# A change to a kernel

A Trainium2 kernel in raw Bass. Each change is traced through the code before it is run; then its result is given, and at the end why.

## The inputs

From the reference program:

~~~python
kernel_name = 'mk_gnn_preln_d4_gnn_r32_41b06c'
~~~

The reference program's inputs, by name, type and shape:

~~~text
x: float32 [3125, 96]
src: int32 [103125]
dst: int32 [103125]
edge_attr_64: float32 [103125, 64]
edge_weight: float32 [103125]
L1_gnn_W_e: float32 [256, 96]
L1_gnn_b_e: float32 [96]
L1_gnn_W_n: float32 [256, 96]
L1_gnn_b_n: float32 [96]
L2_gnn_W1: float32 [96, 96]
L2_gnn_b1: float32 [96]
L2_gnn_W2: float32 [96, 96]
L2_gnn_b2: float32 [96]
L2_gnn_gn1_w: float32 [96]
L2_gnn_gn1_b: float32 [96]
L2_gnn_gn1_a: float32 [96]
L2_gnn_gn2_w: float32 [96]
L2_gnn_gn2_b: float32 [96]
L2_gnn_gn2_a: float32 [96]
L3_gnn_W1: float32 [96, 96]
L3_gnn_b1: float32 [96]
L3_gnn_W2: float32 [96, 96]
L3_gnn_b2: float32 [96]
~~~

## The kernel

This version passes the check below. Parts that the changes do not touch are left out, as marked.

~~~python
from contextlib import ExitStack
import concourse.bass as bass
from concourse import mybir
F32, F16, BF16 = mybir.dt.float32, mybir.dt.float16, mybir.dt.bfloat16
I32, I16 = mybir.dt.int32, mybir.dt.int16
ALU = mybir.AluOpType
ACT = mybir.ActivationFunctionType
AX = mybir.AxisListType
P = 128
N, D, E, DE = 3125, 96, 103125, 64
NT = -(-N // P)
NP = NT * P
# ... lines 13 to 28 left out
NS = 135
LONG = 4
NL = -(-NS // LONG)
# ... lines 32 to 52 left out
LOSCALE = 2048.0
HSCALE = 4096.0
NORM_MAX, LN_MAX = 56.0, 9.75
FIRST = 6
# ... lines 57 to 66 left out
    def sem(self, name):
        return self.ctx.enter_context(self.nc.semaphore(f"{self.stage}_{name}"))
class Chain:
    def __init__(self, eng, sem):
        self.eng, self.sem, self.n = eng, sem, 0
# ... lines 72 to 77 left out
        self.eng, self.sem, self.n = eng, sem, 0
# ... lines 79 to 84 left out
def edge_ranges(nc, src_cols, dst_cols, dst_rows, w_cols, tab_d, tabs_d, base_d, row_d, pair_d, key, smod, weight, unscale, CT):
    with ExitStack() as ctx:
# ... lines 87 to 111 left out
        scale = m.sb("scale", [P, 1], I32)
# ... lines 113 to 121 left out
        stepI = m.sb("stepI", [P, NL, 2, LONG], I16)
# ... lines 123 to 173 left out
        def _(act):
            def twice(a, column):
                nc.scalar.activation(pair[:, a, :, :], column.unsqueeze(2).to_broadcast([P, ETK, 2]), ACT.Copy).then_inc(s_part, 1)
            act.wait_ge(s_scale, 1)
            nc.scalar.activation(weight[:, :], weight[:, :], ACT.Copy, scale=scale[:, :].bitcast(F32)).then_inc(s_scaled, 1)
# ... lines 179 to 197 left out
        def _(dve):
# ... lines 199 to 230 left out
            do(nc.vector.tensor_scalar(scale[:, :], bits[:, :], -1.0, float(2 * BIAS + WTOP), ALU.mult, ALU.add))
            do(nc.vector.tensor_scalar(scale[:, :], scale[:, :], MANTISSA, None, ALU.logical_shift_left))
# ... lines 233 to 276 left out
def build_matrices(nc, tab_d, pair_d, key, smod, weight, CT, indeg, spare, later, C_d, W_d):
    NCOL = 3
    HALF = WC // 2
    with ExitStack() as ctx:
# ... lines 281 to 304 left out
        tp = m.ps("tp", [P, 4, 8, P], F16)
# ... lines 306 to 377 left out
        def _(sp):
# ... lines 379 to 386 left out
            def store(j, b):
# ... lines 388 to 400 left out
                sp.dma_start(C_d[bass.ds(j, 1), :, :].rearrange("o p c -> p (o c)"),
# ... lines 402 to 478 left out
        def _(pe):
# ... lines 480 to 507 left out
            def turn(j, b, g):
# ... lines 509 to 512 left out
                for k in range(first, end):
                    mm = pe.transpose(tp[:, g, k - first, :],
# ... lines 515 to 546 left out
        def _(act):
            act.preload_act_table(ACT.Copy)
            def turned(j, g):
                first, end = TG[g]
                act.wait_ge(s_tp, j * len(TG) + g + 1)
                nc.scalar.activation(CT[:, bass.ds(j, 1), first * P:end * P],
                                     tp[:, g, 0:end - first, :].rearrange("p k d -> p (k d)").unsqueeze(1), ACT.Copy,
                                     accum_out=indeg[:, bass.ds(j * len(TG) + g, 1)]).then_inc(s_ct, 1)
            def node_tile(j, b, before):
                act.wait_ge(s_cst[b], (j - b) * 8 + 1)
                for u in range(0, WPT, 2):
                    act.wait_ge(s_built, j * WPT + u + 2 + 2 * GW)
                    both = slice(u % 4, u % 4 + 2)
                    nc.scalar.activation(Cblk[:, b, :, u * WIN:(u + 2) * WIN].rearrange("p k (w d) -> p w k d", w=2),
                                         win[:, both, 0:WC].rearrange("p w (d k) -> p w k d", d=WIN),
                                         ACT.Copy, scale=0.5).then_inc(s_evac, 2)
                    r, done = WSLOT[u // 2], WSLOT[:u // 2].count(WSLOT[u // 2])
                    act.wait_ge(s_wst[r], j * (16 * WSLOT.count(r)) + 16 * done + 1)
                    nc.scalar.activation(Wtwo[r].rearrange("p (w c) -> p w c", w=2), win[:, both, WC:2 * WC],
                                         ACT.Copy).then_inc(s_evac, 2)
                    if before and u % GW == 2:
                        turned(j - 1, u // GW)
# ... lines 569 to 573 left out
            for g in range(len(TG)):
                turned(NT - 1, g)
def propagate(nc, x_in, x, CT, indeg, src_cols, We, be, Wn, bn, ident, first, P_d, Q_d):
# ... lines 577 to 580 left out
    with ExitStack() as ctx:
# ... lines 582 to 604 left out
        tp = m.ps("tp", [P, 512])
# ... lines 606 to 616 left out
        s_pr = m.sem("term_products_done")
# ... lines 618 to 658 left out
        def _(dve):
# ... lines 660 to 662 left out
            def centre(q):
                t = slice(5 * q, 5 * q + 5)
                dve.wait_ge(s_x[min(q, 1)], 64 if q else 16)
                do(nc.vector.tensor_reduce(mean[:, t], x[:, t, :], AX.X, ALU.add))
                do(nc.vector.tensor_scalar(mean[:, t], mean[:, t], 1.0 / D, None, ALU.mult))
                nc.vector.tensor_tensor(h[:, t, :], x[:, t, :], mean[:, t].unsqueeze(2).to_broadcast([P, 5, D]),
                                        ALU.subtract).then_inc(s_xc, 1)
            def variance(q):
                t = slice(5 * q, 5 * q + 5)
                dve.wait_ge(s_xq, q + 1)
                do(nc.vector.tensor_reduce(var[:, t], g[:, t, :], AX.X, ALU.add))
                nc.vector.tensor_scalar(var[:, t], var[:, t], 1.0 / D, LN_EPS, ALU.mult, ALU.add).then_inc(s_var, 1)
# ... lines 675 to 688 left out
            centre(0)
# ... lines 690 to 694 left out
            centre(1)
            variance(0)
            for q in range(5):
                if q + 2 < 5:
                    centre(q + 2)
                first_values(q)
                if q + 1 < 5:
                    variance(q + 1)
# ... lines 703 to 719 left out
            def normal(q):
                t = slice(5 * q, 5 * q + 5)
                dve.wait_ge(s_root, 7 + q)
                do(nc.vector.reciprocal(rstd[:, t], rstd[:, t]))
                do(nc.vector.scalar_tensor_tensor(g[:, t, :], g[:, t, :], 0.0, rstd[:, t].unsqueeze(2).to_broadcast([P, 5, D]),
                                                  ALU.max, ALU.mult))
                dve.sem_inc(s_h, 1)
# ... lines 727 to 729 left out
            def last_step():
                for k in range(STEPS):
# ... lines 732 to 735 left out
                    if k % 5 == 0 and 0 < k < NT:
                        normal(k // 5 - 1)
                    if k == NT + 1:
                        normal(4)
# ... lines 740 to 778 left out
        def _(act):
# ... lines 780 to 790 left out
            def first_high(q):
                t = slice(5 * q, 5 * q + 5)
                act.wait_ge(s_new, q + 1)
                nc.scalar.activation(U[:, 0, t, 0, :], h[:, t, :], ACT.Copy)
                nc.scalar.activation(g[:, t, :], h[:, t, :], ACT.Copy, scale=ALPHA).then_inc(s_hi, 1)
            def first_low(q):
                t = slice(5 * q, 5 * q + 5)
                act.wait_ge(s_d, q + 1)
                nc.scalar.activation(U[:, 0, t, 1, :], h[:, t, :], ACT.Copy, scale=LOSCALE).then_inc(s_u, 5)
# ... lines 800 to 809 left out
            def low(k, n):
                act.wait_ge(s_acc, n + k + 1)
                if n == 0:
                    nc.scalar.activation(dr[:, k:k + 1], acc[:, k % RING, D2:D2 + 1], ACT.Sqrt, scale=2.0)
                nc.scalar.activation(lo[:, k % RING, :], acc[:, k % RING, D:2 * D], ACT.Copy,
                                     scale=1.0 / LOSCALE).then_inc(s_lo, 1)
# ... lines 816 to 819 left out
            def last_step():
                for k in range(STEPS):
# ... lines 822 to 826 left out
                    if 0 <= t < NT:
                        act.wait_ge(s_tp, t + 1)
                        nc.scalar.activation(hT[:, t % 2, :], tp[0:D, 0:P], ACT.Copy).then_inc(s_hT, 1)
                    t = k - PROD
                    if 0 <= t < NT:
                        act.wait_ge(s_pr, t + 1)
                        if t % 5 == 0 and t >= 10:
                            act.wait_ge(s_pst[t // 5 % 2], t // 10 * 16)
                        nc.scalar.activation(Pn[t // 5 % 2][:, t % 5, :], prod[:, t % 2, 0:D2], ACT.Copy).then_inc(s_P, 1)
                    if k == NT + 1:
                        deviation(4)
            def step(nxt, n):
                for k in range(NT + 1):
                    if k < NT:
                        low(k, n)
                        act.wait_ge(s_new, n + k + 6)
                        nc.scalar.activation(U[:, nxt, k, 0, :], v[:, k % RING, :], ACT.Copy).then_inc(s_hi, 1)
                    if k >= 1:
                        act.wait_ge(s_d, n + k + 5)
                        nc.scalar.activation(U[:, nxt, k - 1, 1, :], d[:, (k - 1) % RING, :], ACT.Copy,
                                             scale=LOSCALE).then_inc(s_u, 1)
# ... lines 848 to 853 left out
        def _(pe):
# ... lines 855 to 883 left out
            def last_step(cur):
                for k in range(NT + PROD):
# ... lines 886 to 888 left out
                    if 0 <= t < NT:
# ... lines 890 to 892 left out
                        pe.transpose(tp[0:D, 0:P], g[:, t, :], ident[:, :]).then_inc(s_tp, 1)
                    t = k - PROD
                    if 0 <= t < NT:
# ... lines 896 to 900 left out
                        pe.matmul(prod[:, t % 2, 0:2 * D2], hT[:, t % 2, :],
                                  Wt[:, :, :].rearrange("p s f -> p (s f)"), start=True, stop=True).then_inc(s_pr, 1)
# ... lines 903 to 909 left out
def gated_edges(nc, src_cols, dst_cols, w_cols, attr, We, Wn, tabs_d, base_d, row_d, P_d, Q_d, ident, first_srcs, x, wdeg, C_d, C_first):
    D2 = 2 * D
    DK = DE + QW
    DG = D + 2
    with ExitStack() as ctx:
        m = Scope(nc, ctx, "layer1")
        aggT = m.sb("aggT", [DG, NP], F32)
        dstF = m.sb("dstF", [P, TS], F32)
        dstI = m.sb("dstI", [P, TS], I32)
        near = m.sb("near", [P, TS + 2 * SE], F32)
        ew = m.sb("ew", [P, TS + 2 * SE], F32)
        srcs = m.sb("srcs", [P, TS], I32)
        tab = m.sb("tab", [1, NL, 2 * LONG], I16)
        base = m.sb("base", [P, NS], F32)
        offs = m.sb("offs", [P, NS], F32)
        slots = m.sb("slots", [P, QW], F32)
        strides = m.sb("strides", [P, NP // QW + 1], F32)
        place = m.sb("place", [P, 1], F32)
        count = m.sb("count", [P, NT], F32)
        left = m.sb("left", [DK, LONG, SE * P], F32)
        right = m.sb("right", [DK, LONG, D2], F32)
        leftx = m.sb("leftx", [DK, SE * P], F32)
        rightx = m.sb("rightx", [DK, D2], F32)
        rows = m.sb("rows", [DK, LONG, SE * P], I16)
        R = m.sb("R", [P, LONG, SE, D2], F32)
        hot = m.sb("hot", [P, 2, SE, QW], F32)
        hotx = m.sb("hotx", [P, SE, QW], F32)
        nearx = m.sb("nearx", [P, SE], F32)
        offx = m.sb("offx", [DK, 1], F32)
        z = m.sb("z", [P, 2, SE, D2], F32)
        y = m.sb("y", [P, 2, SE, D2], F32)
        G = m.sb("G", [P, 2, SE, DG], F32)
        zp = [m.ps(f"zp{h}", [P, SE, 256]) for h in range(2)]
        turn = [zp[h][:, :, :].rearrange("p (b u) f -> p b (u f)", u=2) for h in range(2)]
        sums_of = m.ps("acc", [P, 512])
        acc = [sums_of[:, h * QW:(h + 1) * QW] for h in range(2)]
        gate = m.ps("gate", [P, 512])[:, 0:5 * D].rearrange("p (u f) -> p u f", f=D)
        s_tab = m.sem("step_table_loaded")
        s_srcs = m.sem("sources_loaded")
        s_dst = m.sem("targets_loaded")
        s_wa = m.sem("weights_loaded")
        s_c = m.sem("iotas_made")
        s_init = m.sem("buffers_set")
        s_pair = [m.sem(f"two_steps_loaded{j}") for j in range(2)]
        s_R = [m.sem(f"source_terms_gathered{i}") for i in range(LONG)]
        s_taken = m.sem("waits_taken")
        s_hT = m.sem("turned_onehots_made")
        s_z = m.sem("z_summed")
        s_add = m.sem("z_out")
        s_abs = m.sem("magnitudes_made")
        s_e = m.sem("exponentials_made")
        s_l = m.sem("logarithms_made")
        s_ms = m.sem("gate_log_and_message_made")
        s_g = m.sem("gates_made")
        s_G = m.sem("gated_messages_made")
        s_seg = m.sem("step_aggregated")
        s_acc = m.sem("sums_accumulated")
        s_xoff = m.sem("more_targets_offset")
        s_xT = m.sem("more_turned_onehots_made")
        s_xQ = m.sem("more_target_terms_loaded")
        s_xz = m.sem("more_target_terms_added")
        s_xnear = m.sem("more_slots_made")
        s_xhot = m.sem("more_onehots_made")
        s_xseg = m.sem("more_aggregated")
        s_xacc = m.sem("more_accumulated")
        s_whole = m.sem("more_sums_whole")
        s_turn = m.sem("sums_turned")
        s_v = m.sem("dve_chain")
        block = ctx.enter_context(nc.Block())
        why = "edge_ranges bounds the tables"
        def step_base(eng, reg):
            return nc.s_assert_within(eng.snap(reg), 0, N - 1, skip_runtime_bounds_check_because=why)
        def step_ranges(eng, reg):
            return nc.s_assert_within(eng.snap(reg), 1, NP // QW, skip_runtime_bounds_check_because=why)
        def four_steps(eng, bases, counts, turn):
            eng.load(bases + counts, tab[0:1, bass.ds(turn, 1), :])
        def keep_three(eng, past, regs):
            for a, b in zip(past, regs[LONG - 3:]):
                eng.reg_mov(a, b)
        def tiles(s):
            return TAIL if isinstance(s, int) and s == NS - 1 else SE
        def past(b, v):
            return nc.s_assert_within(b + v * QW, 0, N - 1, skip_runtime_bounds_check_because=why)
        @block.sync
        def _(sp):
            bases = [sp.alloc_register(f"sp_base{r}") for r in range(LONG)]
            counts = [sp.alloc_register(f"sp_ranges{r}") for r in range(LONG)]
            held_bases = [sp.alloc_register(f"sp_held_base{r}") for r in range(2)]
            held_counts = [sp.alloc_register(f"sp_held_ranges{r}") for r in range(2)]
            more = sp.alloc_register("sp_more")
            sp.reg_mov(more, 0)
            sp.dma_start(tab[:, :, :], tabs_d).then_inc(s_tab, 16)
            sp.dma_start(srcs[:, :], src_cols[:, 0:TS]).then_inc(s_srcs, 16)
            sp.dma_start(base[:, :], base_d).then_inc(s_dst, 16)
            sp.dma_start(dstI[:, :], dst_cols[:, 0:TS]).then_inc(s_dst, 16)
            for i in range(LONG):
                sp.dma_start(right[0:DE, i, 0:D], We[2 * D:, :]).then_inc(s_wa, 16)
                sp.dma_start(right[0:DE, i, D:], Wn[2 * D:, :]).then_inc(s_wa, 16)
            sp.dma_start(ew[:, 2 * SE:], w_cols[:, 0:TS]).then_inc(s_wa, 16)
            sp.wait_ge(s_tab, 16)
            def loads(j, s):
                two = slice(2 * j, 2 * j + 2)
                edges = bass.ds(s * (SE * P), 2 * SE * P)
                sp.wait_ge(s_z, s + 2)
                sp.sem_inc(s_taken, 1)
                sp.dma_start(rows[DE:DK, two, :].rearrange("p i e -> p (i e)"),
                             row_d[:, edges].to_broadcast([QW, 2 * SE * P])).then_inc(s_pair[j], 16)
                sp.dma_start(left[0:DE, two, :].rearrange("p i e -> p (i e)"), attr[:, edges]).then_inc(s_pair[j], 16)
                for i in range(2 * j, 2 * j + 2):
                    sp.dma_start(right[DE:DK, i, :], Q_d[bass.ds(step_base(sp, bases[i]), QW), :]).then_inc(s_pair[j], 16)
            def more_loads(base, count):
                b = step_base(sp, base)
                n = step_ranges(sp, count)
                with sp.If(n > 1):
                    with sp.Fori(1, n, 1) as v:
                        sp.wait_ge(s_xz, sp.snap(more) + 1)
                        sp.sem_inc(s_taken, 1)
                        sp.reg_add(more, more, 1)
# ... lines 1028 to 1033 stand in the diff
                    more_loads(bases[i], counts[i])
                for i in range(2):
                    sp.reg_mov(held_bases[i], bases[2 + i])
                    sp.reg_mov(held_counts[i], counts[2 + i])
                four_steps(sp, bases, counts, four + 1)
                loads(0, four * LONG + 4)
# ... lines 1040 to 1047 stand in the diff
        @block.gpsimd
        def _(pool):
            small = dict(allow_small_or_imprecise_dtypes=True)
            nc.gpsimd.iota(place[:, :], pattern=[[0, 1]], base=-DE, channel_multiplier=1, **small).then_inc(s_c, 1)
            nc.gpsimd.iota(slots[:, :], pattern=[[1, QW]], base=0, channel_multiplier=0, **small).then_inc(s_c, 1)
            nc.gpsimd.iota(strides[:, :], pattern=[[QW, NP // QW + 1]], base=0, channel_multiplier=0, **small).then_inc(s_c, 1)
            for s in range(NS):
                i = s % LONG
                if s == 1:
                    pool.wait_ge(s_srcs, 16)
                if s >= LONG - 1:
                    pool.wait_ge(s_ms, s)
                for u in range(tiles(s)):
                    at_u = first_srcs[:, u:u + 1] if s == 0 else srcs[:, s * SE + u:s * SE + u + 1]
                    nc.gpsimd.indirect_dma_start(
                        R[:, i, u, :], None, P_d,
                        bass.IndirectOffsetOnAxis(ap=at_u, axis=0)).then_inc(s_R[i], 16)
        @block.vector
        def _(dve):
            do = Chain(dve, s_v)
            bases = [dve.alloc_register(f"dve_base{r}") for r in range(LONG)]
            counts = [dve.alloc_register(f"dve_ranges{r}") for r in range(LONG)]
            past_bases = [dve.alloc_register(f"dve_past_base{r}") for r in range(3)]
            past_counts = [dve.alloc_register(f"dve_past_ranges{r}") for r in range(3)]
            more_t = dve.alloc_register("dve_more_turned")
            more_a = dve.alloc_register("dve_more_summed")
            dve.reg_mov(more_t, 0)
            dve.reg_mov(more_a, 0)
            def turned(i, s, turn):
                if i % 2 == 0:
                    dve.wait_ge(s_pair[i // 2], turn * 64 + 64)
                nc.vector.tensor_scalar(left[DE:DK, i, :], rows[DE:DK, i, :], offs[DE:DK, bass.ds(s, 1)], None,
                                        ALU.is_equal).then_inc(s_hT, 1)
            def more_turned(i, s, count):
                n = step_ranges(dve, count)
                with dve.If(n > 1):
                    with dve.Fori(1, n, 1) as v:
                        dve.wait_ge(s_xz, dve.snap(more_t) + 1)
                        dve.reg_add(more_t, more_t, 1)
                        nc.vector.tensor_tensor(offx[DE:DK, :], offs[DE:DK, bass.ds(s, 1)], strides[DE:DK, bass.ds(v, 1)],
# ... lines 1088 to 1143 left out
            def step(i, s, turn, last):
# ... lines 1145 to 1158 left out
                if not last:
                    turned((i + 2) % LONG, s + 2, turn + i // 2)
# ... lines 1161 to 1175 left out
            dve.wait_ge(s_wa, 144)
# ... lines 1177 to 1180 left out
            turned(0, 0, 0)
            turned(1, 1, 0)
# ... lines 1183 to 1208 left out
        def _(act):
# ... lines 1210 to 1224 left out
            def softplus(h, s):
                act.wait_ge(s_abs, s + 1)
                n = tiles(s)
                nc.scalar.activation(y[:, h, 0:n, :], y[:, h, 0:n, :], ACT.Exp, scale=-1.0).then_inc(s_e, 1)
# ... lines 1229 to 1242 left out
        def _(pe):
# ... lines 1244 to 1254 left out
            pe.wait_ge(s_wa, 144)
# ... lines 1256 to 1324 left out
def turn_plan():
    slots, turned, out = {}, 0, 0
    for n in range(FIRST, NT):
        for half in range(2):
            ready = 0 if n == FIRST and half == 0 else max(FIRST - 1, n - 2 + half)
            outs = [out] if out < turned and (n, half) != (FIRST + 1, 0) else []
            turn = turned if turned <= ready else None
            slots[n, half] = outs, turn
            out += len(outs)
            turned += turn is not None
    return slots, out
def residual_gcn(nc, x, ident, C_d, C_first, layers):
    slots, last = turn_plan()
    halves = (range(0, NT // 2), range(NT // 2, NT))
    with ExitStack() as ctx:
        m = Scope(nc, ctx, "layer2")
        C = m.sb("C", [P, NT - FIRST, NT, P], F16)
# ... lines 1342 to 1360 left out
        acc = m.ps("acc", [P, FIRST, 512])
        tp = m.ps("tp", [P, 512])
        pr = m.ps("pr", [P, 512])
        first_mean, tot = pr[:, D:2 * D], acc[:, 1, 0:2 * D]
        NL = len(layers)
        PARAMS = 16 * (5 * NL + 2)
        s_par = m.sem("parameters_loaded")
        CG = [(j, min(j + 5, NT)) for j in range(FIRST, NT, 5)]
# ... lines 1369 to 1382 left out
        s_pr = m.sem("products_done")
# ... lines 1384 to 1390 left out
        def piece(q):
            return slice(5 * q, 5 * q + 5)
        @block.sync
        def _(sp):
            for i, (w, b, gw, gb, ga) in enumerate(layers):
                sp.dma_start(W[:, i, :], w).then_inc(s_par, 16)
                for q, vct in enumerate((b, gw, gb, ga)):
                    sp.dma_start(vec[:, i, q, :], vct.rearrange("(o f) -> o f", o=1).to_broadcast([P, D])).then_inc(s_par, 16)
            for c, vct in enumerate(layers[0][2:4]):
                sp.dma_start(col[:, c:c + 1], vct.rearrange("(f o) -> f o", o=1)).then_inc(s_par, 16)
            for q, (first, end) in enumerate(CG):
                for j in range(first, end):
                    sp.dma_start(C[:, j - FIRST, :, :].rearrange("p k d -> p (k d)"), C_d[j, :, :]).then_inc(s_C[q], 16)
        @block.gpsimd
        def _(pool):
            for i in range(NL):
# ... lines 1407 to 1416 left out
        def _(dve):
# ... lines 1418 to 1423 left out
            def centre(q):
                t = piece(q)
                step(nc.vector.tensor_reduce(mean_x[:, t], x[:, t, :], AX.X, ALU.add))
                step(nc.vector.tensor_scalar(mean_x[:, t], mean_x[:, t], 1.0 / D, None, ALU.mult))
                nc.vector.tensor_tensor(h[:, t, :], x[:, t, :], mean_x[:, t].unsqueeze(2).to_broadcast([P, 5, D]),
                                        ALU.subtract).then_inc(s_xc, 1)
            def variance(q):
                t = piece(q)
                dve.wait_ge(s_xq, q + 1)
                step(nc.vector.tensor_reduce(var_x[:, t], cv[:, t, :], AX.X, ALU.add))
                nc.vector.tensor_scalar(var_x[:, t], var_x[:, t], 1.0 / D, LN_EPS, ALU.mult, ALU.add).then_inc(s_var, 1)
            def normal(q):
                t = piece(q)
                dve.wait_ge(s_root, q + 1)
                step(nc.vector.reciprocal(rstd[:, t], rstd[:, t]))
                step(nc.vector.tensor_scalar(rstd[:, t], rstd[:, t], HSCALE, None, ALU.mult))
                nc.vector.scalar_tensor_tensor(h[:, t, :], h[:, t, :], 0.0, rstd[:, t].unsqueeze(2).to_broadcast([P, 5, D]),
                                               ALU.max, ALU.mult).then_inc(s_h, 1)
            def low(i, q):
                t = piece(q)
                dve.wait_ge(s_hi, 5 * i + q + 1)
                nc.vector.tensor_tensor(U[:, t, 1, :], h[:, t, :], U[:, t, 0, :], ALU.subtract).then_inc(s_U, 1)
            def scales():
                dve.wait_ge(s_par, PARAMS)
# ... lines 1448 to 1466 left out
                for i in range(NL):
# ... lines 1468 to 1470 left out
            def whole(i, n):
                dve.wait_ge(s_lo, i * NT + n + 1)
                nc.vector.tensor_tensor(agg[:, n % AB, :], agg[:, n % AB, :], acc[:, n % FIRST, 0:D],
                                        ALU.add).then_inc(s_agg, 1)
            def conv(i, n):
                dve.wait_ge(s_pr, i * NT + n + 1)
# ... lines 1477 to 1484 left out
            def spare(i, q):
                t = piece(q)
# ... lines 1487 to 1508 left out
            def scaled(q):
                t = piece(q)
                step(nc.vector.tensor_tensor(cv[:, t, :], cv[:, t, :], wide(sd), ALU.mult))
            def residual(q):
                t = piece(q)
# ... lines 1514 to 1516 left out
            centre(0)
            centre(1)
            variance(0)
            for q in range(5):
                if q + 2 < 5:
                    centre(q + 2)
                normal(q)
                if q + 1 < 5:
                    variance(q + 1)
                low(0, q)
            scales()
            for i in range(NL):
                for n in range(FIRST):
                    whole(i, n)
                for n in range(FIRST, NT):
# ... lines 1532 to 1542 left out
                if i == 0:
                    scaled(0)
                    residual(0)
                    for q in range(1, 5):
                        scaled(q)
# ... lines 1548 to 1554 left out
        def _(act):
            act.preload_act_table(ACT.Sqrt)
            def squared(q):
                act.wait_ge(s_xc, q + 1)
                nc.scalar.activation(cv[:, piece(q), :], h[:, piece(q), :], ACT.Square).then_inc(s_xq, 1)
            def root(q):
                act.wait_ge(s_var, q + 1)
                nc.scalar.sqrt(stat[:, 2, piece(q)], stat[:, 1, piece(q)]).then_inc(s_root, 1)
            def high(i, q):
                act.wait_ge(s_h, 5 * i + q + 1)
                nc.scalar.activation(U[:, piece(q), 0, :], h[:, piece(q), :], ACT.Copy).then_inc(s_hi, 1)
            def lows(i, n):
# ... lines 1567 to 1569 left out
                nc.scalar.activation(agg[:, n % AB, :], acc[:, n % FIRST, D:2 * D], ACT.Copy).then_inc(s_lo, 1)
            def turned(i, n):
                act.wait_ge(s_tp, i * NT + n + 1)
                if n >= 2:
                    act.wait_ge(s_pr, i * NT + n - 1)
                nc.scalar.activation(hT[:, n % 2, :], tp[0:D, 0:P], ACT.Copy).then_inc(s_hT, 1)
# ... lines 1576 to 1591 left out
            for i in range(NL):
                for n in range(FIRST):
                    lows(i, n)
                for n in range(FIRST, NT):
                    for half in range(2):
                        outs, t = slots[n, half]
                        if t is not None:
                            turned(i, t)
# ... lines 1600 to 1605 left out
                turned(i, NT - 1)
# ... lines 1607 to 1614 left out
        def _(pe):
            def product(j, k):
                block_j = C_first[:, j, k, :] if j < FIRST else C[:, j - FIRST, k, :]
                return pe.matmul(acc[:, j % FIRST, 0:2 * D], block_j, U[:, k, :, :].rearrange("p a f -> p (a f)"),
                                 start=(k == 0), stop=(k == NT - 1))
            def turn(i, n):
# ... lines 1621 to 1623 left out
                pe.transpose(tp[0:D, 0:P], agg[:, n % AB, :], ident[:, :]).then_inc(s_tp, 1)
            def weigh(i, n):
# ... lines 1626 to 1630 left out
                pe.matmul(pr[:, 0:D], hT[:, n % 2, :], W[:, i, :], start=True, stop=True).then_inc(s_pr, 1)
            for i in range(NL):
                for q in range(4):
                    pe.wait_ge(s_U, 5 * i + q + 1)
                    for k in range(5 * q, 5 * q + 5):
                        for j in range(FIRST):
                            product(j, k)
                pe.wait_ge(s_U, 5 * i + 5)
                for j in range(FIRST):
# ... lines 1640 to 1642 left out
                for n in range(FIRST, NT):
                    for half in range(2):
                        outs, t = slots[n, half]
                        if n == FIRST + 1 and half == 0:
# ... lines 1647 to 1652 left out
                        if half == 0:
                            if i == 0:
                                for q, (first, end) in enumerate(CG):
                                    if n == first:
                                        pe.wait_ge(s_C[q], 16 * (end - first))
                            pe.wait_ge(s_agg, i * NT + n - FIRST + 1)
                        for k in halves[half]:
                            mm = product(n, k)
                    mm.then_inc(s_acc, 1)
                for t in range(last, NT - 1):
                    weigh(i, t)
                turn(i, NT - 1)
                weigh(i, NT - 1)
                pe.wait_ge(s_sum, (i + 1) * (NT - 3))
                pe.matmul(tot, ones[:, :], total[:, :, :].rearrange("p a f -> p (a f)"), start=True, stop=False,
                          skip_group_check=True)
                for n, rows in ((NT - 2, P), (NT - 1, LAST)):
                    pe.wait_ge(s_cv, i * NT + n + 1)
                    pe.matmul(tot[:, 0:D], ones[0:rows, :], cv[0:rows, n, :], start=False, stop=(n == NT - 1),
                              skip_group_check=True)
                    pe.wait_ge(s_sq, i * NT + n + 1)
                    mm = pe.matmul(tot[:, D:2 * D], ones[0:rows, :], sq[0:rows, n % SQ, :], start=False, stop=(n == NT - 1),
                                   skip_group_check=True)
                mm.then_inc(s_tot, 1)
def stream_plan(orders, slots):
    holder, last, uses, loads = [None] * slots, [None] * slots, [], []
    for u, j in enumerate(j for order in orders for j in order):
        hit = j in holder
        if not hit:
            s = holder.index(None) if None in holder else min(range(slots), key=lambda q: last[q])
            loads.append((j, s, last[s]))
            holder[s] = j
        s = holder.index(j)
        last[s] = u
        uses.append((j, s, not hit))
    return uses, loads
def weighted_gcn(nc, x, W_d, wdeg, unscale, layers, out):
# ... lines 1690 to 1695 stand in the diff
    uses, loads = stream_plan(orders, RW)
    with ExitStack() as ctx:
        m = Scope(nc, ctx, "layer3")
        ring = m.sb("ring", [P, RW, P, NT], F32)
        turn = m.sb("turn", [P, RT, NT, P], F32)
        h = m.sb("h", [P, NT, D], F32)
        V = m.sb("V", [P, NL, NT, D], F32)
        ident = m.sb("ident", [P, P], F32)
        colno = m.sb("colno", [P, P], F32)
        W = m.sb("W", [D, 2, D], F32)
        bias = m.sb("bias", [P, 2, D], F32)
        stat = m.sb("stat", [P, 3, NT], F32)
        dinv = m.sb("dinv", [P, NT], F32)
        pos = m.sb("pos", [P, NT], F32)
        hT = m.sb("hT", [D, 2, P], F32)
        part = m.sb("part", [P, 2, D], F32)
        ex = m.sb("ex", [P, 5, D], F32)
        tp = m.ps("tp", [P, 4, 512])
        acc = m.ps("acc", [P, 4, 512])
        s_par = m.sem("parameters_loaded")
        s_W = [m.sem(f"W_slot{s}_loaded") for s in range(RW)]
        s_turn = m.sem("W_by_source_tile_first")
        s_turn2 = m.sem("W_by_source_tile_rest")
        s_c = m.sem("iotas_made")
        s_v = m.sem("dve_chain")
        s_var = m.sem("centred_or_root_wanted")
        s_root = m.sem("square_or_root_made")
        WANTED = {step: n + 1 for n, step in enumerate("c0 d c1 v0 c2 v1 c3 v2 c4 v3 v4".split())}
        MADE = {step: n + 1 for n, step in enumerate("q0 d q1 r0 q2 r1 q3 r2 q4 r3 r4".split())}
        s_h = m.sem("h_made")
        s_tp = m.sem("h_turned")
        s_hT = m.sem("turned_h_out")
        s_pr = m.sem("hV_done")
        s_V = m.sem("scaled_made")
        s_acc = m.sem("aggregates_done")
        s_o = m.sem("conv_tiles_made")
        s_exp = m.sem("exponentials_wanted")
# ... lines 1733 to 1744 left out
        def _(sp):
            for i, (w, b) in enumerate(layers):
                sp.dma_start(W[:, i, :], w).then_inc(s_par, 16)
                sp.dma_start(bias[:, i, :], b.rearrange("(o f) -> o f", o=1).to_broadcast([P, D])).then_inc(s_par, 16)
# ... lines 1749 to 1765 left out
        def _(dve):
            do = Chain(dve, s_v)
            mean, var, rstd = stat[:, 0, :], stat[:, 1, :], stat[:, 2, :]
            def centre(q):
                t = slice(5 * q, 5 * q + 5)
                do(nc.vector.tensor_reduce(mean[:, t], x[:, t, :], AX.X, ALU.add))
                do(nc.vector.tensor_scalar(mean[:, t], mean[:, t], 1.0 / D, None, ALU.mult))
                nc.vector.tensor_tensor(h[:, t, :], x[:, t, :], mean[:, t].unsqueeze(2).to_broadcast([P, 5, D]),
                                        ALU.subtract).then_inc(s_var, 1)
            def variance(q):
                t = slice(5 * q, 5 * q + 5)
                dve.wait_ge(s_root, MADE[f"q{q}"])
                do(nc.vector.tensor_reduce(var[:, t], V[:, 0, t, :], AX.X, ALU.add))
                nc.vector.tensor_scalar(var[:, t], var[:, t], 1.0 / D, LN_EPS, ALU.mult, ALU.add).then_inc(s_var, 1)
            def normal(q):
                t = slice(5 * q, 5 * q + 5)
                dve.wait_ge(s_root, MADE[f"r{q}"])
                do(nc.vector.reciprocal(rstd[:, t], rstd[:, t]))
                nc.vector.scalar_tensor_tensor(h[:, t, :], h[:, t, :], 0.0, rstd[:, t].unsqueeze(2).to_broadcast([P, 5, D]),
                                               ALU.max, ALU.mult).then_inc(s_h, 1)
            def log_softmax(g):
                t = group(g)
                top, tot = stat[:, 0, t], stat[:, 1, t]
                do(nc.vector.tensor_reduce(top, h[:, t, :], AX.X, ALU.max))
                do(nc.vector.tensor_tensor(h[:, t, :], h[:, t, :], top.unsqueeze(2).to_broadcast([P, 5, D]), ALU.subtract))
                dve.sem_inc(s_exp, 1)
                do(nc.vector.tensor_tensor(x[:, t, :], x[:, t, :], h[:, t, :], ALU.add))
                dve.wait_ge(s_e, 2 * g + 1)
                do(nc.vector.tensor_reduce(tot, ex[:, :, :], AX.X, ALU.add))
                dve.sem_inc(s_exp, 1)
                dve.wait_ge(s_e, 2 * g + 2)
                nc.vector.tensor_tensor(x[:, t, :], x[:, t, :], stat[:, 2, t].unsqueeze(2).to_broadcast([P, 5, D]),
                                        ALU.subtract).then_inc(s_fin, 1)
            def by_source(u):
                j, s, load = uses[u]
                if load:
                    dve.wait_ge(s_W[s], landed[u])
                if u >= RT:
                    dve.wait_ge(s_acc, u - RT + 1)
                nc.vector.tensor_copy(turn[:, u % RT, KA:, :],
# ... lines 1806 to 1812 stand in the diff
                    one.then_inc(s_turn2, 1)
            centre(0)
            dve.wait_ge(s_c, 2)
            do(nc.vector.tensor_tensor(ident[:, :], ident[:, :], colno[:, :], ALU.is_equal))
            do(nc.vector.tensor_scalar(dinv[:, :], wdeg[:, :], 1.0, None, ALU.add))
            do(nc.vector.tensor_scalar(pos[:, :], dinv[:, :], 0.0, None, ALU.is_gt))
            do(nc.vector.tensor_scalar(dinv[:, :], dinv[:, :], 1e-30, None, ALU.max))
            dve.sem_inc(s_var, 1)
            centre(1)
            dve.wait_ge(s_root, MADE["d"])
            do(nc.vector.reciprocal(dinv[:, :], dinv[:, :]))
            do(nc.vector.tensor_tensor(dinv[:, :], dinv[:, :], pos[:, :], ALU.mult))
            def scaled(i, k):
# ... lines 1826 to 1855 stand in the diff
                base = i * NT
                for n, j in enumerate(orders[i]):
                    dve.wait_ge(s_acc, base + n + 1)
                    if base + n + RT < NL * NT:
                        by_source(base + n + RT)
                    if n == 0:
                        dve.wait_ge(s_V, base + NT)
                    do(nc.vector.scalar_tensor_tensor(part[:, n % 2, :], acc[:, n % 4, 0:D], unscale[:, :], V[:, i, j, :],
                                                      ALU.mult, ALU.add))
                    nc.vector.scalar_tensor_tensor(h[:, j, :], part[:, n % 2, :], dinv[:, j:j + 1], bias[:, i, :],
                                                   ALU.mult, ALU.add).then_inc(s_o, 1)
                    if i == 0 and n >= TURN + 1:
                        scaled(1, n - TURN - 1)
                    if i == 1 and n % 5 == 4:
                        dve.wait_ge(s_o, base + n + 1)
                        log_softmax(n // 5)
                if i == 0:
                    for k in range(NT - TURN - 1, NT):
                        scaled(1, k)
# ... lines 1875 to 1880 stand in the diff
                nc.scalar.activation(V[:, 0, t, :], h[:, t, :], ACT.Square).then_inc(s_root, 1)
            def root(q):
                t = slice(5 * q, 5 * q + 5)
                act.wait_ge(s_var, WANTED[f"v{q}"])
                nc.scalar.sqrt(stat[:, 2, t], stat[:, 1, t]).then_inc(s_root, 1)
            def by_source(u):
                j, s, load = uses[u]
                if load:
                    act.wait_ge(s_W[s], landed[u])
                if u >= RT:
                    act.wait_ge(s_acc, u - RT + 1)
                nc.scalar.activation(turn[:, u % RT, 0:KA, :], ring[:, s, :, 0:KA].rearrange("p d k -> p k d"),
                                     ACT.Copy).then_inc(s_turn, 1)
            def piece(u, k):
                j, s, load = uses[u]
# ... lines 1896 to 1902 stand in the diff
                nc.scalar.activation(hT[:, k % 2, :], tp[0:D, k % 4, 0:P], ACT.Copy if i == 0 else ACT.Relu).then_inc(s_hT, 1)
            squared(0)
            act.wait_ge(s_var, WANTED["d"])
            nc.scalar.sqrt(dinv[:, :], dinv[:, :]).then_inc(s_root, 1)
            squared(1)
# ... lines 1908 to 1925 stand in the diff
                for n in range(NT):
                    if i == 0 and n >= TURN:
                        turned(1, n - TURN)
                    if i * NT + n + RT < NL * NT:
                        by_source(i * NT + n + RT)
                    if i == 1 and n % 5 == 4:
                        g = n // 5
                        act.wait_ge(s_exp, 2 * g + 1)
                        nc.scalar.activation(ex[:, :, :], h[:, group(g), :], ACT.Exp).then_inc(s_e, 1)
                        act.wait_ge(s_exp, 2 * g + 2)
                        nc.scalar.activation(stat[:, 2, group(g)], stat[:, 1, group(g)], ACT.Ln).then_inc(s_e, 1)
                if i == 0:
                    for k in range(NT - TURN, NT):
                        turned(1, k)
        @block.tensor
        def _(pe):
            pe.wait_ge(s_par, 16 * 2 * NL)
            def turned(i, k):
                if k >= 4:
                    pe.wait_ge(s_V, i * NT + k - 3)
                if i == 1:
                    pe.wait_ge(s_o, k + 1)
                pe.transpose(tp[0:D, k % 4, 0:P], h[:, k, :], ident[:, :]).then_inc(s_tp, 1)
            def product(i, k):
                pe.wait_ge(s_hT, i * NT + k + 1)
                pe.matmul(tp[:, k % 4, P:P + D], hT[:, k % 2, :], W[:, i, :], start=True, stop=True).then_inc(s_pr, 1)
            for k in range(NT + 1):
                if k < NT:
                    pe.wait_ge(s_h, k // 5 + 1)
                    turned(0, k)
                if k >= 1:
                    product(0, k - 1)
            for i in range(NL):
                base = i * NT
                for n in range(NT):
                    if base + n >= 4:
                        pe.wait_ge(s_o, base + n - 3)
                    pe.wait_ge(s_turn, base + n + 1)
                    pe.wait_ge(s_turn2, base + n + 1)
                    for k in range(NT):
                        if n == 0:
                            pe.wait_ge(s_V, base + k + 1)
                        mm = pe.matmul(acc[:, n % 4, 0:D], turn[:, (base + n) % RT, k, :], V[:, i, k, :],
                                       start=(k == 0), stop=(k == NT - 1))
                    mm.then_inc(s_acc, 1)
                    if i == 0 and n >= TURN:
                        turned(1, n - TURN)
                    if i == 0 and n >= TURN + 1:
                        product(1, n - TURN - 1)
                if i == 0:
                    for k in range(NT - TURN, NT + 1):
                        if k < NT:
                            turned(1, k)
                        product(1, k - 1)
def gnn(nc, x, src_cols, dst_cols, dst_rows, attr, w_cols, We, be, Wn, bn, W1, b1, W2, b2,
# ... lines 1981 to 1983 left out
    tabs_d = nc.dram_tensor("step_table", [1, NL, 2 * LONG], I16, kind="Internal").ap()
    base_d = nc.dram_tensor("step_bases", [P, NS], F32, kind="Internal").ap()
    Q_d = nc.dram_tensor("target_terms", [NP, 2 * D], F32, kind="Internal").ap()
    C_d = nc.dram_tensor("C_blocks", [NT, P, NP], F16, kind="Internal").ap()
# ... lines 1988 to 1990 left out
    with ExitStack() as outer:
# ... lines 1992 to 1996 left out
        with ExitStack() as inner:
# ... lines 1998 to 2000 left out
            with ExitStack() as ctx:
# ... lines 2002 to 2006 left out
                build_matrices(nc, tab_d, pair_d, key, smod, weight, CT, indeg, xs, ident, C_d, W_d)
            propagate(nc, x, xs, CT, indeg, src_cols, We, be, Wn, bn, ident, first, P_d, Q_d)
        wdeg = o.sb("wdeg", [P, NT], F32)
        with ExitStack() as inner:
            C_first = Scope(nc, inner, "graph").sb("C_first", [P, FIRST, NT, P], F16)
            gated_edges(nc, src_cols, dst_cols, w_cols, attr, We, Wn, tabs_d, base_d, row_d, P_d, Q_d, ident, first, xs, wdeg, C_d, C_first)
            residual_gcn(nc, xs, ident, C_d, C_first, ((W1, b1, g1w, g1b, g1a), (W2, b2, g2w, g2b, g2a)))
# ... lines 2014 to 2050 left out
~~~

## The check

Each version is built for the chip and then run in the instruction-level simulator with its race detector on. The run must end, and the outputs must be finite and agree with the reference within bounds. A version can fail by a data race, a semaphore race, a deadlock, NaN or inf, wrong values, a read of memory that it has not written, or a refusal by the build. The simulator fills memory that was never written with NaN and refuses most reads of bytes that still belong to an earlier tile. The race detector takes semaphore waits and drains, with what follows from them, as order. Queue order serves between TensorE's matmuls and transposes, except in the row-tile case below; on another engine it does not order a compute instruction's write after an earlier compute instruction's read, whatever the distance. It also counts as data races, when nothing orders them, two engines on one PSUM bank and 32-partition quadrant, reads included; two matmuls from different row tiles of one tiling mode into one bank and quadrant; and two Pool instructions in which different Q7 cores both read or both write the same 16 partitions, the cores being counted from each operand's start partition. A wait on an engine's compute instruction covers its earlier compute instructions. Most reads of SBUF or PSUM bytes last written under another tensor's name are refused, padding included.

## Change 1, to the kernel above

~~~diff
--- before.py
+++ after.py
@@ -1028,6 +1028,8 @@
                         sp.dma_start(rightx[DE:DK, :], Q_d[bass.ds(past(b, v), QW), :]).then_inc(s_xQ, 16)
             four_steps(sp, bases, counts, 0)
             loads(0, 0)
+            for j in range(FIRST):
+                sp.dma_start(C_first[:, j, :, :].rearrange("p k d -> p (k d)"), C_d[j, :, :]).then_inc(s_wa, 16)
             with sp.Fori(0, NL - 1) as four:
                 loads(1, four * LONG + 2)
                 for i in range(2):
@@ -1040,8 +1042,6 @@
                 for i in range(2):
                     more_loads(held_bases[i], held_counts[i])
             loads(1, (NL - 1) * LONG + 2)
-            for j in range(FIRST):
-                sp.dma_start(C_first[:, j, :, :].rearrange("p k d -> p (k d)"), C_d[j, :, :]).then_inc(s_wa, 16)
             for i in range(NS - (NL - 1) * LONG):
                 more_loads(bases[i], counts[i])
             sp.wait_ge(s_wa, 16 * (2 * LONG + 1 + FIRST))
@@ -1690,6 +1690,7 @@
     RW = 9
     RT = 3
     KA = 16
+    K0 = 8
     TURN = 2
     NL = len(layers)
     orders = (list(range(NT)), list(range(NT))[::-1])
@@ -1806,7 +1807,7 @@
                                       ring[:, s, :, KA:].rearrange("p d k -> p k d")).then_inc(s_turn2, 1)
             def piece(u, k):
                 j, s, load = uses[u]
-                if k == KA:
+                if k == K0:
                     dve.wait_ge(s_W[s], landed[u])
                 one = nc.vector.tensor_copy(turn[:, u % RT, k, :], ring[:, s, :, k])
                 if k == NT - 1:
@@ -1826,30 +1827,16 @@
                 dve.wait_ge(s_pr, i * NT + k + 1)
                 nc.vector.tensor_scalar(V[:, i, k, :], tp[:, k % 4, P:P + D], dinv[:, k:k + 1], None,
                                         ALU.mult).then_inc(s_V, 1)
-            dve.wait_ge(s_par, 16 * 2 * NL)
             variance(0)
             normal(0)
-            centre(2)
-            variance(1)
-            normal(1)
-            centre(3)
-            for k in range(0, 5):
-                scaled(0, k)
-            variance(2)
-            normal(2)
-            centre(4)
-            for k in range(5, 10):
-                scaled(0, k)
-            variance(3)
-            normal(3)
-            for k in range(10, 15):
-                scaled(0, k)
-            variance(4)
-            normal(4)
-            for k in range(15, NT):
-                scaled(0, k)
-                if k >= KA:
-                    piece(0, k)
+            for q in range(1, 5):
+                if q + 1 < 5:
+                    centre(q + 1)
+                variance(q)
+                normal(q)
+            for k in range(K0, NT):
+                piece(0, k)
+            dve.wait_ge(s_par, 16 * 2 * NL)
             for u in range(1, RT):
                 by_source(u)
             for i in range(NL):
@@ -1875,6 +1862,9 @@
         @block.scalar
         def _(act):
             act.preload_act_table(ACT.Sqrt)
+            def scaled(k):
+                act.wait_ge(s_pr, k + 1)
+                nc.scalar.activation(V[:, 0, k, :], tp[:, k % 4, P:P + D], ACT.Copy, scale=dinv[:, k:k + 1]).then_inc(s_V, 1)
             def squared(q):
                 t = slice(5 * q, 5 * q + 5)
                 act.wait_ge(s_var, WANTED[f"c{q}"])
@@ -1896,7 +1886,7 @@
                 if k == 0:
                     act.wait_ge(s_W[s], landed[u])
                 one = nc.scalar.activation(turn[:, u % RT, k, :], ring[:, s, :, k], ACT.Copy)
-                if k == KA - 1:
+                if k == K0 - 1:
                     one.then_inc(s_turn, 1)
             def turned(i, k):
                 act.wait_ge(s_tp, i * NT + k + 1)
@@ -1908,18 +1898,21 @@
             root(0)
             squared(2)
             root(1)
-            for k in range(NT):
-                turned(0, k)
-                if k >= NT - KA:
-                    piece(0, k - (NT - KA))
-                if k == 4:
+            for k in range(NT + 1):
+                if k < NT:
+                    turned(0, k)
+                if k > 0:
+                    scaled(k - 1)
+                if k == 1:
                     squared(3)
                     root(2)
-                if k == 9:
+                if k == 5:
                     squared(4)
                     root(3)
-                if k == 14:
+                if k == 9:
                     root(4)
+                if k >= NT - K0 and k < NT:
+                    piece(0, k - (NT - K0))
             for u in range(1, RT):
                 by_source(u)
             for i in range(NL):
~~~

### Trace

1. The hunks, in order.
 - Layer 1, SP: the six `C_first` loads, each `.then_inc(s_wa, 16)`, move from after the `Fori` loop to just after `loads(0, 0)`. They touch `C_first`, `C_d` and `s_wa`.
 - Layer 3 constants: `K0 = 8` is added.
 - DVE `piece`: the `s_W` wait moves from k = 16 to k = 8.
 - DVE body: the `scaled(0, k)` calls go, centre/variance/normal become a loop, pieces 8..24 follow, and the `s_par` wait moves later.
 - ACT: a new `scaled(k)` reads `tp[:, k % 4, P:P + D]` and `dinv`, writes `V[:, 0, k, :]` and increments `s_V`.
 - ACT `piece`: `s_turn` is raised at k = 7.
 - ACT loop: NT + 1 trips, with squared/root moved to k = 1, 5 and 9, and pieces 0..7 at k = 17..24.

2. Hunk 1, counts on `s_wa`. SP first issues eight `right` loads and one `ew` load, 9 × 16 = 144. DVE and PE both run `wait_ge(s_wa, 144)`, which must mean those nine. The six added loads bring the total to 240, equal to the closing `16 * (2 * LONG + 1 + FIRST)` = 16 × 15. The total is right; the partial value 144 is now in doubt.

3. What stood between the nine and the six before? The `Fori` loop ran 33 trips (NL = 34), each calling `loads`, which waits on `s_z`. The loop's first `loads(0, 4)` needs `s_z >= 6`, and its load into slot 0 needs a z sum that consumes `right`, hence PE past its 144 wait. It also needs turned one-hots from DVE, which come after DVE's 144 wait (`turned(0, 0, 0)` stands after it). Both 144 waits were therefore over before any `C_first` increment.

4. What stands between them now? `sp.wait_ge(s_tab, 16)` covers only the table load; `four_steps` loads registers; `loads(0, 0)` waits `s_z >= 2`. Can that be a true z sum? Step 0's z needs `turned(0, 0, 0)`, which waits `s_pair[0] >= 64`, which is raised only by loads issued after this very `s_z` wait. So the 2 must come from a starting credit: slot reuse needs step s − 3 summed, a count of s − 2, and the wait asks s + 2, so the credit is 4. The line that gives the credit is left out.

5. Does the credit imply the nine loads have landed? Only if its line stands behind a 144 wait. No printed SP line supplies that, and nothing printed shows DVE or PE past 144. The `s_pair` loads are issued without waiting for completion. So on the printed lines the six can be issued with the nine still in flight. Each DMA posts its increments per engine, and the Trainium skill's DMA page says completion is not FIFO per issuing engine and that two in-flight DMAs sharing one semaphore let a wait pass early. For example, eight of the nine plus one `C_first` load gives 144 with `ew` missing. On HWDGE the unused 16 − k share of an increment is even posted at once. Thus DVE's and PE's wait can be met by different increments.

6. `C_first` itself: it is allocated in the `inner` scope before `gated_edges`, so it has its own bytes in layer 1. Its source `C_d` was stored two stages earlier. Layer 2 reads it after the closing 240 wait. The move is harmless for the data.

7. `K0` and pieces. ACT copies k = 0..7 with `s_W` waited at 0 and increments `s_turn` once at 7. DVE copies 8..24, waits at 8 and increments `s_turn2` once at 24. Together that covers 25 columns. At u = 3, ACT's `by_source` writes 0..15 of the same slot, of which DVE wrote 8..15; `act.wait_ge(s_acc, 1)` follows PE's waits on both counts. Covered.

8. Order of `s_var`. DVE now emits c0 d c1 v0 c2 v1 c3 v2 c4 v3 v4, exactly `WANTED`. ACT emits q0 d q1 r0 q2 r1, then q3 r2 at k = 1, q4 r3 at k = 5, r4 at k = 9: exactly `MADE`.

9. Could layer 3 deadlock? ACT k = 1: `turned(0, 1)` needs PE's transpose 1 (`s_h` 1), and `scaled(0)` needs product 0, issued after transpose 1. Then `squared(3)` needs centre 3, which follows normal 1, fed by r1 before the loop. At k = 5, transpose 5 needs `s_V >= 2`, given at ACT k = 2, and `s_h` 2. Centre 4 follows normal 2, fed by r2. At k = 9, v4 follows normal 3, fed by r3. Trip 20 needs normal 4, fed by r4. Trip 25 runs only `scaled(24)` after product 24. It runs through.

10. Do `V[:, 0]`'s two uses clash? `squared(q)` writes it as scratch and DVE reduces it in `variance(q)`. ACT `scaled(k)` waits `s_pr`, behind `s_hT`, `s_tp` and `s_h` for that k // 5, and `normal` follows the variance. Squared(4) at k = 5 writes tiles 20..24, far past scaled tile 4. The read precedes the overwrite.

11. `tp` banks: transpose k + 4 waits `s_V >= k + 1`, so ACT's scaled(k) is done with bank k % 4. `hT[:, k % 2]` is rewritten after `s_tp` k + 1; transpose k is behind product k − 2 in PE's queue, and a wait covers earlier instructions.

12. Operands and visibility: a Copy from PSUM with a `[P, 1]` scale fits what the Trainium skill's ScalarE page allows, per-partition pointer operands included. `dinv` is finished before normal 0, so it reaches ACT through `s_h` and `s_tp`. DVE reads `V[:, 0]` behind `dve.wait_ge(s_V, base + NT)` = 25. DVE's own `s_V` increments for layer i = 1 follow products that PE issues after its `s_V >= 25`. The moved `s_par` wait still precedes the first `bias` read, and PE has its own for `W`.

13. Weighing: layer 3 closes everywhere. The open fault is `s_wa`: 144 of a possible 240, with the removed distance of the loop no longer keeping the last six increments away from DVE's and PE's waits. It hangs on the unseen credit line of `s_z`; unless that follows a 144 wait, a semaphore race should be reported in layer 1, before layer 3 is reached. That is the expected first failure.

Verdict before the run: it fails with a semaphore race (chance of passing: 21 in 100).

### Result

The version failed with a semaphore race.

~~~text
SemaphoreRace: PE (I-18493) waits for semaphore $171 layer1_weights_loaded >= 144, which can be met by SP (I-14419) (incremented it to 16), SP (I-14420) (incremented it to 32), SP (I-14421) (incremented it to 48), SP (I-14422) (incremented it to 64), SP (I-14423) (incremented it to 80), SP (I-14424) (incremented it to 96), SP (I-14425) (incremented it to 112), SP (I-14426) (incremented it to 128), SP (I-14427) (incremented it to 144) and also by SP (I-14425) (incremented it to 112), SP (I-14426) (incremented it to 128), SP (I-14427) (incremented it to 144), SP (I-14448) (incremented it to 160), SP (I-14449) (incremented it to 176), SP (I-14450) (incremented it to 192), SP (I-14451) (incremented it to 208), SP (I-14452) (incremented it to 224), SP (I-14453) (incremented it to 240): on hardware the wait may pass after either.
~~~

## Trying a fix

Steps 5 and 13 found this: I-14419 to I-14427 are the nine loads that make 144, and I-14448 to I-14453 the six `C_first` loads on `s_wa`. The six need order behind the nine; an SP wait for 144 before them serves PE's and DVE's waits alike.

~~~diff
--- before.py
+++ after.py
@@ -1029,4 +1029,5 @@
             four_steps(sp, bases, counts, 0)
             loads(0, 0)
+            sp.wait_ge(s_wa, 144)
             for j in range(FIRST):
                 sp.dma_start(C_first[:, j, :, :].rearrange("p k d -> p (k d)"), C_d[j, :, :]).then_inc(s_wa, 16)
~~~

With the wait, all nine increments have landed before SP issues a `C_first` load, so no late increment can stand in for an early one at either 144 wait. The nine loads depend on nothing later, so SP cannot deadlock there; the total stays 240 and no semaphore or space is added. The remaining risk is a fault in layer 3 that this one hid, though steps 8 to 12 close its counts and orders. Chance of passing: 83 in 100.

The patched version passed the check.

The pass confirms the cause. The fault is cured with more order than needed: the wait also puts SP's following loads behind the nine, while a semaphore of their own for the six, awaited before the stage ends, would put neither them nor those loads behind the nine. Layer 3's hunks passed together, not singly; no chip ran it.

## Why change 1 failed

An increment that a wait did not count is safe when it is ordered after the wait, or after the increments that the wait counted. The loop's `s_z` waits had put the six behind the 144 waits, as far as the printed lines show, since those that raise `s_z` are left out; the early place gave neither order, and the patch supplies the second. A chip would be at risk too: PE or DVE could go on with a weight or `ew` load incomplete.

The trace in hindsight. Step 5 decided it, and step 3 rightly named the earlier protection. Step 4 leaves the starting credit of `s_z` to a left-out line, as it says; the message settles that the credit does not order the six loads behind the nine or behind PE's wait. The message names PE alone, but DVE's wait for the same count is likely open too.

To carry over. When an instruction is moved earlier and increments a semaphore that others await at a partial total, check that its increment is still ordered after each such wait or after the increments that the wait counts; otherwise add a wait that gives one of these orders, or give the instruction a semaphore of its own.
